# A change to a kernel

A Trainium2 kernel in Tile for eight cores. Each change is traced through the code before it is run; then its result is given, and at the end why.

## The inputs

From the reference program:

~~~python
kernel_name = 'mk_adj_preln_d1_adj_r2_3ef6f4'
~~~

The reference program's inputs, by name, type and shape, before any split over the cores:

~~~text
x: bfloat16 [2048, 512]
adj: bfloat16 [2048, 2048]
L0_gnn_W1: bfloat16 [512, 64]
L0_gnn_W2: bfloat16 [64, 64]
L0_gnn_W3: bfloat16 [512, 64]
L0_gnn_U1_0: bfloat16 [512, 512]
L0_gnn_U1_1: bfloat16 [512, 512]
L0_gnn_U2_0: bfloat16 [512, 512]
L0_gnn_U2_1: bfloat16 [512, 512]
L0_gnn_gamma: bfloat16 [512]
L0_gnn_beta: bfloat16 [512]
~~~

## The kernel

This version passes the check below.

~~~python
import math
from concourse import mybir
from concourse.libnrt import PhysicalAddress, get_dma_mask_from_physical, logical_to_physical_core_id
from concourse.masks import make_identity
F32 = mybir.dt.float32
BF16 = mybir.dt.bfloat16
ALU = mybir.AluOpType
ACTF = mybir.ActivationFunctionType
AX = mybir.AxisListType
N = 2048
D = 512
DA = 64
EPS = 1e-5
NIT = 10
NE = 7
ND = 1408
NC = 1536
FLOOR = 0.0999 / N
KW = 130
CUT = 320
GROUPS = [list(range(8))]
def input_shard_spec():
    rows = (("core_a", "core_b", "hbm"), None)
    return {"x": rows, "adj": rows}
def kernel(tc, ins, outs):
    nc = tc.nc
    x, adj, out = ins["x"], ins["adj"], outs[0]
    V, S, G, T = nc.vector, nc.scalar, nc.gpsimd, nc.tensor
    SYNC = mybir.DependencyInfo(mybir.DependencyClass.Sync, mybir.DependencyReason.DATA)
    E = mybir.EngineType
    with (
        tc.sbuf_pool(name="const", bufs=1) as cp,
        tc.sbuf_pool(name="work", bufs=2) as wp,
        tc.sbuf_pool(name="tiny", bufs=4) as tp,
        tc.psum_pool(name="psL", bufs=3) as psL,
        tc.psum_pool(name="psT", bufs=2) as psT,
        tc.manual_schedule(engines={E.PE, E.DVE, E.Activation, E.Pool}),
    ):
        def acc_tile(shape):
            return psL.tile(shape, F32, name="pl")
        def tr_tile(shape, dt=BF16):
            return psT.tile(shape, dt, name="pt")
        S.preload_act_table_set("natural_log_exp_and_others")
        warm_src = cp.tile([128, 512], BF16, name="warm_src")
        V.memset(warm_src[:], 0.0)
        x_sb = cp.tile([128, 2, D], BF16, name="x_sb")
        for t in range(2):
            nc.sync.dma_start(out=x_sb[:, t, :], in_=x[t * 128 : (t + 1) * 128, :])
        W1 = cp.tile([128, 4, DA], BF16, name="W1")
        WKQ = cp.tile([128, 4, 2 * DA], BF16, name="WKQ")
        W2 = cp.tile([DA, DA], BF16, name="W2")
        nc.sync.dma_start(out=WKQ[:, :, :DA], in_=ins["L0_gnn_W3"][:, :].rearrange("(k p) m -> p k m", p=128))
        nc.sync.dma_start(out=W1[:], in_=ins["L0_gnn_W1"][:, :].rearrange("(k p) m -> p k m", p=128))
        nc.sync.dma_start(out=W2[:], in_=ins["L0_gnn_W2"][:, :])
        gam = cp.tile([128, D], BF16, name="gam")
        bet = cp.tile([128, D], BF16, name="bet")
        ident = cp.tile([128, 128], BF16, name="ident")
        make_identity(nc, ident[:])
        eps_t = cp.tile([128, 1], F32, name="eps_t")
        G.memset(eps_t[:], EPS)
        ones = cp.tile([128, 128], BF16, name="ones")
        G.memset(ones[:], 1.0)
        oF = [[cp.tile([128, m, D], BF16, name="oF%d%d" % (t, m)) for m in (3, 4)] for t in range(2)]
        for o in oF[0] + oF[1]:
            G.memset(o[:], 0.0)
        def warm(src, count, wid=512):
            if count < 1:
                return
            pt = acc_tile([128, 512])
            for _ in range(count):
                T.matmul(pt[:, :wid], lhsT=src[:, :128], rhs=src[:, :wid], start=True, stop=True)
        def copy(eng, dst, src):
            if eng == "v":
                V.tensor_copy(out=dst, in_=src)
            else:
                S.activation(out=dst, in_=src, func=ACTF.Copy)
        def gather(dst, src, pat):
            with tc.collective(replica_groups=GROUPS, shared_outs=[dst], sems=1) as cc:
                (recv,) = cc.sems
                inc = cc.remote_dma_broadcast_einops(dst, src, remote_sem=recv, repeat=pat)
                cc.wait_inc(recv, inc, acquire=[dst])
        def rstd_of(mv, tag):
            rstd = wp.tile([128, 1], F32, name="rstd_" + tag)
            S.activation(out=rstd[:], in_=mv[:, 1:2], func=ACTF.Ln, bias=eps_t[:], scale=1.0)
            S.activation(out=rstd[:], in_=rstd[:], func=ACTF.Exp, scale=-0.5)
            return rstd
        warm(warm_src, 9)
        h = cp.tile([128, 2, D], BF16, name="h")
        hT = cp.tile([128, 4, 256], BF16, name="hT")
        w1t = cp.tile([DA, 4, 128], BF16, name="w1t")
        def bn(src, tag):
            st = wp.tile([128, 6], F32, name="st_" + tag)
            V.bn_stats(out=st[:], in_=src)
            return st
        def aggr(st, tag):
            mv = wp.tile([128, 2], F32, name="mv_" + tag)
            V.bn_aggr(out=mv[:], in_=st[:])
            return mv
        mv0 = aggr(bn(x_sb[:, 0, :], "a"), "a")
        mv1 = aggr(bn(x_sb[:, 1, :], "a"), "a")
        rstd0 = rstd_of(mv0, "a")
        rstd1 = rstd_of(mv1, "a")
        hn = wp.tile([128, D], BF16, name="hn")
        V.tensor_scalar(out=hn[:], in0=x_sb[:, 0, :], scalar1=mv0[:, 0:1], scalar2=rstd0[:], op0=ALU.subtract, op1=ALU.mult)
        nmr = wp.tile([128, 1], F32, name="nmr")
        V.tensor_scalar(out=nmr[:], in0=mv1[:, 0:1], scalar1=rstd1[:], scalar2=-1.0, op0=ALU.mult, op1=ALU.mult)
        V.tensor_scalar(out=h[:, 0, :], in0=hn[:], scalar1=0.0, scalar2=None, op0=ALU.max)
        S.activation(out=h[:, 1, :], in_=x_sb[:, 1, :], func=ACTF.Relu, scale=rstd1[:], bias=nmr[:])
        pw = tr_tile([DA, 4, 128])
        for k in range(4):
            T.transpose(pw[:, k, :], W1[:, k, :], ident[:])
        copy("v", w1t[:], pw[:])
        def transp(src2, dst, t):
            pt = tr_tile([128, 4, 128])
            for k in range(4):
                T.transpose(pt[:, k, :], src2[:, t, k * 128 : (k + 1) * 128], ident[:])
            return lambda eng: copy(eng, dst[:, :, t * 128 : (t + 1) * 128], pt[:])
        def proj(lo, eng):
            dst = cp.tile([DA, 256], BF16, name="pj%d" % lo)
            pk = acc_tile([DA, 256])
            for k in range(4):
                T.matmul(pk[:], lhsT=WKQ[:, k, lo : lo + DA], rhs=hT[:, k, :], start=(k == 0), stop=(k == 3))
            copy(eng, dst[:], pk[:])
            return dst
        adjT = cp.tile([128, 16, 256], BF16, name="adjT")
        warm(warm_src, 1)
        transp(h, hT, 0)("v")
        pw2 = acc_tile([128, 4, DA])
        for k in range(4):
            T.matmul(pw2[:, k, :], lhsT=w1t[:, k, :], rhs=W2[:], start=True, stop=True)
        copy("v", WKQ[:, :, DA:], pw2[:])
        transp(h, hT, 1)("s")
        kt = cp.tile([DA, 2, 128], BF16, name="kt")
        KT0 = [cp.tile([DA, 8, 128], BF16, name="KT0%d" % t) for t in range(2)]
        def key(t):
            pk = acc_tile([DA, 128])
            for k in range(4):
                T.matmul(pk[:], lhsT=WKQ[:, k, :DA], rhs=hT[:, k, t * 128 : (t + 1) * 128], start=(k == 0), stop=(k == 3))
            copy("v", kt[:, t, :], pk[:])
        hF = cp.tile([128, 16, D], BF16, name="hF")
        kqF = cp.tile([128, 16, KW], BF16, name="kqF")
        shared = [KT0[0][:], KT0[1][:], hF[:], kqF[:]]
        first_cc = tc.collective(replica_groups=GROUPS, shared_outs=shared, sems=4)
        cc = first_cc.__enter__()
        def share(i, src, pat):
            inc = cc.remote_dma_broadcast_einops(shared[i], src, remote_sem=cc.sems[i], repeat=pat)
            cc.wait_inc(cc.sems[i], inc, acquire=[shared[i]])
        key(0)
        share(0, kt[:, 0, :], "R p f -> S p R f")
        key(1)
        share(1, kt[:, 1, :], "R p f -> S p R f")
        share(2, h[:], "R p t d -> S p (R t) d")
        qt = proj(DA, "v")
        kq = cp.tile([128, 2, KW], BF16, name="kq")
        G.memset(kq[:], 1.0)
        lnf = cp.tile([128, 1], F32, name="lnf")
        G.memset(lnf[:, 0:1], 0.5 * math.log(FLOOR))
        tab = cp.tile([128, 2, NIT + 1], F32, name="tab")
        for n in range(NIT):
            G.memset(tab[:, 0, n : n + 1], 0.5 ** (n + 1))
            G.memset(tab[:, 1, n : n + 1], -(0.5 ** (n + 1)))
        G.memset(tab[:, 0, NIT : NIT + 1], 0.5 ** NIT)
        G.memset(tab[:, 1, NIT : NIT + 1], 0.0)
        def rows_kq(t, e):
            pk = tr_tile([128, 128], F32)
            for k in range(4):
                T.matmul(pk[:], lhsT=hT[:, k, t * 128 : (t + 1) * 128], rhs=WKQ[:, k, :], start=(k == 0), stop=(k == 3))
            copy(e, kq[:, t, :128], pk[:])
        def half_logits(qt, t, rhs):
            pl = acc_tile([128, 1024])
            for b in range(2):
                T.matmul(pl[:, b * 512 : (b + 1) * 512], lhsT=qt[:, t * 128 : (t + 1) * 128], rhs=rhs(b), start=True, stop=True)
            return pl
        class Row:
            def __init__(self, key):
                self.lead = key[1] == "0"
                self.P = cp.tile([128, N], BF16, name="P" + key[1])
                self.mx = wp.tile([128, 2], F32, name="mx")
                self.f = wp.tile([128, 1], F32, name="f")
                self.nm = [None, None]
                self.ss = wp.tile([128, 2], F32, name="ss")
                self.stot = wp.tile([128, 1], F32, name="stot")
                self.w = wp.tile([128, 1], F32, name="w")
                self.fac = wp.tile([128, 2, NIT + 1], F32, name="fac")
                self.df = wp.tile([128, NIT + 1], F32, name="df")
                self.th = wp.tile([128, 1], F32, name="th")
                self.lim = wp.tile([128, 1], F32, name="lim")
                self.half = [None, None]
            def max(self, c):
                r = V.reduce_max(out=self.mx[:, c : c + 1], in_=self.half[c][:], axis=AX.X)
                self.nm[c] = wp.tile([128, 1], F32, name="nm%d" % c)
                return V.tensor_scalar(out=self.nm[c][:], in0=self.mx[:, c : c + 1], scalar1=self.mx[:, 0:1], scalar2=-1.0, op0=ALU.max, op1=ALU.mult)
            def exp(self, c):
                S.activation(out=self.P[:, c * 1024 : (c + 1) * 1024], in_=self.half[c][:], func=ACTF.Exp,
                             bias=self.nm[c][:], scale=1.0, accum_out=self.ss[:, c : c + 1])
            def factor(self):
                S.activation(out=self.f[:], in_=self.mx[:, 0:1], func=ACTF.Exp, bias=self.nm[1][:], scale=1.0)
            def rescale(self):
                V.tensor_scalar(out=self.P[:, :1024], in0=self.P[:, :1024], scalar1=self.f[:], scalar2=None, op0=ALU.mult)
            def start(self):
                S.activation(out=self.w[:], in_=self.ss[:, 0:1], func=ACTF.Ln, scale=self.f[:], bias=self.ss[:, 1:2])
                S.activation(out=self.th[:], in_=self.w[:], func=ACTF.Exp, scale=0.5, bias=lnf[:, 0:1])
            def factors(self):
                S.activation(out=self.fac[:], in_=tab[:], func=ACTF.Exp, scale=self.w[:])
                G.tensor_tensor(out=self.df[:], in0=self.fac[:, 1, :], in1=self.fac[:, 0, :], op=ALU.subtract)
            def limits(self):
                G.tensor_scalar(out=self.w[:], in0=self.w[:], scalar1=math.log(FLOOR), scalar2=None, op0=ALU.add)
                G.tensor_scalar(out=self.stot[:], in0=self.ss[:, 0:1], scalar1=self.f[:], scalar2=self.ss[:, 1:2], op0=ALU.mult, op1=ALU.add)
                G.tensor_scalar(out=self.lim[:], in0=self.stot[:], scalar1=0.1, scalar2=None, op0=ALU.mult)
            def act(self, nd=ND, slack=True):
                self.nd = nd
                self.rl = tp.tile([128, 1], F32, name="rl")
                self.sg = tp.tile([128, 1], F32, name="sg")
                ja = wp.tile([128, N - 1280], BF16, name="ja")
                jb = wp.tile([128, N - 1280], BF16, name="jb")
                S.activation(out=jb[:, : N - nd], in_=self.P[:, nd:], func=ACTF.Sign, bias=self.th[:], scale=-1.0, accum_out=self.sg[:])
                S.activation(out=ja[:, : N - nd], in_=self.P[:, nd:], func=ACTF.Relu, bias=self.th[:], scale=-1.0, accum_out=self.rl[:])
                if not slack:
                    return
                u = tp.tile([128, 1], F32, name="u")
                G.tensor_scalar(out=u[:], in0=self.sg[:], scalar1=float(N - nd), scalar2=self.th[:], op0=ALU.add, op1=ALU.mult)
                self.u2 = tp.tile([128, 1], F32, name="u2")
                G.tensor_scalar(out=self.u2[:], in0=u[:], scalar1=-0.5, scalar2=self.lim[:], op0=ALU.mult, op1=ALU.add)
            def dve(self, cols):
                jv = wp.tile([128, N], BF16, name="jv")
                self.dr = tp.tile([128, 1], F32, name="dr")
                V.scalar_tensor_tensor(out=jv[:, :cols], in0=self.P[:, :cols], scalar=self.th[:], in1=self.P[:, :cols],
                                       op0=ALU.is_lt, op1=ALU.mult, accum_out=self.dr[:])
            def act_count(self, keep=False):
                self.sg = tp.tile([128, 1], F32, name="sg")
                self.room = tp.tile([128, 1], F32, name="room")
                self.jb = jb = cp.tile([128, 512], BF16, name="jw%d" % keep) if keep else wp.tile([128, N - 1280], BF16, name="jb")
                S.activation(out=jb[:, : N - NC], in_=self.P[:, NC:], func=ACTF.Sign, bias=self.th[:], scale=-1.0, accum_out=self.sg[:])
            def act_room(self):
                S.activation(out=self.room[:], in_=self.sg[:], func=ACTF.Identity, bias=self.goal[:], scale=-0.5)
            def dve_sum(self, op, dst):
                jv = wp.tile([128, N], BF16, name="jv")
                V.tensor_scalar(out=jv[:, :NC], in0=self.P[:, :NC], scalar1=self.th[:], scalar2=None, op0=op, op1=ALU.add, accum_out=dst[:])
            def turn(self, n):
                col = lambda name: tp.tile([128, 1], F32, name=name)
                c1, g, m1, t1, room, s, rt = (col(name) for name in ("c1", "g", "m1", "t1", "room", "s", "rt"))
                self.dve_sum(ALU.is_lt, c1)
                self.act(NC, False)
                S.activation(out=g[:], in_=self.sg[:], func=ACTF.Identity, scale=0.5, bias=c1[:])
                self.dve_sum(ALU.min, m1)
                yield
                G.tensor_scalar(out=t1[:], in0=g[:], scalar1=0.5 * (N - NC) - NC, scalar2=self.th[:], op0=ALU.add, op1=ALU.mult)
                G.tensor_scalar(out=room[:], in0=self.rl[:], scalar1=t1[:], scalar2=self.lim[:], op0=ALU.subtract, op1=ALU.add)
                self.dr = m1
                self.upd(n, room)
                self.goal = col("goal")
                yield
                V.tensor_tensor(out=s[:], in0=room[:], in1=m1[:], op=ALU.subtract)
                V.reciprocal(out=rt[:], in_=self.th[:])
                yield
                S.activation(out=self.goal[:], in_=s[:], func=ACTF.Identity, scale=rt[:], bias=g[:])
            def count(self):
                self.dr = tp.tile([128, 1], F32, name="dr")
                self.dve_sum(ALU.is_lt, self.dr)
            def slack(self):
                u3 = tp.tile([128, 1], F32, name="u3")
                G.tensor_tensor(out=u3[:], in0=self.u2[:], in1=self.rl[:], op=ALU.add)
                return u3
            def upd(self, n, room, eng=G):
                q = tp.tile([128, 1], F32, name="q")
                eng.tensor_scalar(out=q[:], in0=self.dr[:], scalar1=room[:], scalar2=self.df[:, n + 1 : n + 2], op0=ALU.is_le, op1=ALU.mult)
                eng.tensor_scalar(out=self.th[:], in0=q[:], scalar1=self.fac[:, 0, n + 1 : n + 2], scalar2=self.th[:], op0=ALU.add, op1=ALU.mult)
        class Filler:
            def __init__(self, gen):
                self.gen, self.pend, self.cols = gen(self), [], ND
            def later(self, d, fn, cols=ND):
                p = [d, fn, cols]
                self.pend.append(p)
                return p
            def done(self, p):
                while any(p is o for o in self.pend):
                    yield 1
            def slot(self, hold=False):
                for p in self.pend:
                    p[0] = max(p[0] - 1, hold)
                due = [p for p in self.pend if p[0] <= 0]
                self.pend = [p for p in self.pend if p[0] > 0]
                self.cols = max([p[2] for p in due], key=lambda c: abs(c - ND), default=ND)
                for p in due:
                    p[1]()
                if self.gen is not None and next(self.gen, 0) == 0:
                    self.gen = None
            def flush(self):
                while self.gen is not None or self.pend:
                    self.slot()
        def step(r, n, fill=None, hot=False, acted=False):
            nd = fill.cols if fill is not None else ND
            if n < NE - 1:
                if not acted:
                    r.act(nd)
                r.dve(nd)
                r.upd(n, r.slack())
            elif n < NE:
                r.rest = r.turn(n)
                next(r.rest)
                next(r.rest)
            else:
                r.act_count(hot)
                if n == NE:
                    next(r.rest)
                    next(r.rest, None)
                r.count()
                r.act_room()
                if not r.lead or n < NIT - 1:
                    r.upd(n, r.room)
            if fill is not None:
                fill.slot(n == NE - 1)
                if hot:
                    warm(r.jb, hot)
        def search(rows, fill, level):
            a, b = rows
            fill.cols = ND
            step(b, 0, fill, acted=True)
            for n in range(1, NIT):
                step(a, n, fill, 7 if n == NIT - 2 else 0)
                if n == NIT - 1:
                    level(True)
                step(b, n, fill)
            fill.flush()
        def mm(po, AT, t, X, at, js, first=0, last=15, cols=slice(None)):
            for j in js:
                T.matmul(po, lhsT=AT[:, j, t * 128 : (t + 1) * 128], rhs=X[:, at(j), cols], start=(j == first), stop=(j == last))
        def halves(ca, cb, heat, first, own, ahead, mid=(lambda: None,) * 3):
            ca.compare(0)
            ca.compare(1)
            ca.product(0)
            ca.compare(2)
            cb.level()
            ca.product(1)
            ahead(heat[0])
            ca.compare(3)
            ca.product(2)
            ca.product(3)
            ahead(heat[1])
            cb.spread()
            own()
            cb.compare(0)
            cb.compare(1)
            ca.sum(4)
            cb.product(0)
            first()
            ahead(heat[2])
            cb.compare(2)
            cb.product(1)
            ahead(heat[3])
            cb.compare(3)
            mid[0]()
            cb.product(2)
            mid[1]()
            cb.product(3)
            mid[2]()
            cb.sum(4)
        class Cut:
            def __init__(self, r, AT, t, po, X, sums=None):
                self.ms, self.due, self.cols = {}, [], slice(None)
                self.r, self.AT, self.t, self.po, self.X, self.sums = r, AT, t, po, X, sums
            def level(self, decide=False):
                r = self.r
                self.pt = pt = tr_tile([128, 128], F32)
                dg = [wp.tile([128, 128], BF16, name="dg%d" % i) for i in range(1 + decide)]
                if decide:
                    step = wp.tile([128, 128], BF16, name="step")
                    for d, f in ((step, r.df), (dg[0], r.fac[:, 0, :])):
                        V.tensor_scalar(out=d[:], in0=ident[:], scalar1=r.th[:], scalar2=f[:, NIT : NIT + 1], op0=ALU.mult, op1=ALU.mult)
                    V.scalar_tensor_tensor(out=dg[1][:], in0=r.dr[:].to_broadcast([128, 128]), scalar=r.room[:], in1=step[:], op0=ALU.is_le, op1=ALU.mult)
                else:
                    S.activation(out=dg[0][:], in_=ident[:], func=ACTF.Copy, scale=r.th[:])
                for i, d in enumerate(dg):
                    T.matmul(pt[:], lhsT=ones[:], rhs=d[:], start=(i == 0), stop=(i == decide))
                if decide:
                    warm(warm_src, 3)
            def spread(self, eng="s"):
                self.thb = wp.tile([128, 128], BF16, name="thb")
                copy(eng, self.thb[:], self.pt[:])
            def part(self, c):
                return self.AT[:, c * 4 : c * 4 + 4, self.t * 128 : (self.t + 1) * 128]
            def compare(self, c):
                self.ms[c] = wp.tile([128, 4, 128], BF16, name="m")
                V.tensor_tensor(out=self.ms[c][:], in0=self.part(c), in1=self.thb[:].unsqueeze(1).to_broadcast([128, 4, 128]), op=ALU.is_ge)
            def product(self, c):
                V.tensor_tensor(out=self.part(c), in0=self.ms[c][:], in1=self.part(c), op=ALU.mult)
                self.mul(c)
            def mul(self, c):
                mm(self.po, self.AT, self.t, self.X, at1, range(4 * c, 4 * c + 4), cols=self.cols)
                if self.sums is not None:
                    two = tp.tile([128, 2, 128], BF16, name="two%d" % self.t)
                    G.tensor_tensor(out=two[:], in0=self.part(c)[:, 0:2], in1=self.part(c)[:, 2:4], op=ALU.add)
                    self.due = self.due + [(two, c)]
            def sum(self, n):
                for two, c in self.due[:n]:
                    for i in range(2):
                        T.matmul(self.sums, lhsT=two[:, i], rhs=ones[:, 0:1], start=(c == 0 and i == 0), stop=(c == 3 and i == 1))
                self.due = self.due[n:]
        at0 = lambda j: j
        at1 = lambda j: (j % 8) * 2 + j // 8
        def prep(r, early=False):
            a, b = r
            if not early:
                b.exp(0)
            a.factor()
            a.exp(1)
            last = b.max(1)
            a.rescale()
            if not early:
                b.factor()
                b.rescale()
            a.start()
            a.dve(N)
            if early:
                b.factor()
                b.exp(0)
                b.rescale()
            b.exp(1)
            b.start()
            a.limits()
            a.factors()
            a.upd(0, a.lim)
            b.limits()
            b.act(ND)
            b.factors()
            return last
        ra, rb = Row("00"), Row("01")
        k0 = lambda t: (lambda b: KT0[t][:, 4 * b : 4 * b + 4, :])
        ra.half[0] = half_logits(qt, 0, k0(0))
        ra.half[1] = half_logits(qt, 0, k0(1))
        rb.half[0] = half_logits(qt, 1, k0(0))
        ra.max(0)
        ra.exp(0)
        rows_kq(0, "s")
        rows_kq(1, "s")
        share(3, kq[:], "R p t d -> S p (R t) d")
        first_cc.__exit__(None, None, None)
        ra.max(1)
        rb.max(0)
        rb.half[1] = half_logits(qt, 1, k0(1))
        prep((ra, rb), True)
        for t in range(2):
            turned = nc.sync.dma_start_transpose(out=adjT[:, :, t * 128 : (t + 1) * 128], in_=adj[t * 128 : (t + 1) * 128, :])
        U = {}
        late = []
        for nm in ("U1_1", "U2_1", "U1_0", "U2_0"):
            U[nm] = cp.tile([128, 4, D], BF16, name=nm)
            late.append(nc.sync.dma_start(out=U[nm][:], in_=ins["L0_gnn_" + nm][:, :].rearrange("(k p) m -> p k m", p=128)))
        late.append(nc.sync.dma_start(out=gam[:], in_=ins["L0_gnn_gamma"][:].unsqueeze(0).to_broadcast([128, D])))
        late.append(nc.sync.dma_start(out=bet[:], in_=ins["L0_gnn_beta"][:].unsqueeze(0).to_broadcast([128, D])))
        for i in late:
            tc.add_manual_dep(i.ins, turned.ins.name, SYNC, reason="the neighbours' columns first")
        rs = cp.tile([128, 2], F32, name="rs")
        rsum = cp.tile([128, 2], F32, name="rsum")
        Xf1 = cp.tile([128, 2, D], BF16, name="Xf1")
        Xf1T = cp.tile([128, 4, 256], BF16, name="Xf1T")
        wv = cp.tile([128, 2, D], BF16, name="wv")
        wF = cp.tile([128, 16, D], BF16, name="wF")
        def scaled(dst, po, sc):
            return lambda: S.activation(out=dst, in_=po[:], func=ACTF.Copy, scale=sc)
        def proj_mm(po, XT, t, Wt, first=True, last=True):
            for k in range(4):
                T.matmul(po[:], lhsT=XT[:, k, t * 128 : (t + 1) * 128], rhs=Wt[:, k, :], start=(first and k == 0), stop=(last and k == 3))
        def fill0(f):
            warm(rb.P, 8)
            pr = acc_tile([128, 2])
            for t in range(2):
                for j in range(16):
                    T.matmul(pr[:, t : t + 1], lhsT=adjT[:, j, t * 128 : (t + 1) * 128], rhs=ones[:, 0:1], start=(j == 0), stop=(j == 15))
            def norm():
                V.tensor_scalar(out=rsum[:], in0=pr[:], scalar1=1.0, scalar2=1e-12, op0=ALU.add, op1=ALU.max)
                V.reciprocal(out=rs[:], in_=rsum[:])
            f.later(2, norm)
            yield 1
            po, got, turned = {}, {}, {}
            def rows(t):
                po[t] = acc_tile([128, D])
                T.matmul(po[t][:], lhsT=ident[:], rhs=h[:, t, :], start=True, stop=False)
                for j in range(0, 16, 8):
                    mm(po[t][:], adjT, t, hF, at0, range(j, j + 8), first=-1)
                    if j:
                        got[t] = f.later(2, lambda: copy("s", Xf1[:, t, :], po[t][:]), 1536)
                    yield 1
            def turn(t):
                yield from f.done(got[t])
                e = transp(Xf1, Xf1T, t)
                turned[t] = f.later(2, lambda: e("v"), 1344)
            def out(t):
                yield from f.done(turned[t])
                po = acc_tile([128, D])
                proj_mm(po, Xf1T, t, U["U1_1"])
                turned[t] = f.later(1, scaled(wv[:, t, :], po, rs[:, t : t + 1]), 1568)
            yield from rows(0)
            yield from rows(1)
            yield from turn(0)
            yield 1
            yield from turn(1)
            yield from out(0)
            yield 1
            yield from out(1)
            yield from f.done(turned[1])
            gather(wF[:], wv[:], "R p t d -> S p (R t) d")
        AT0 = cp.tile([128, 16, 256], BF16, name="AT")
        nc.sync.dma_start_transpose(out=AT0[:, :, 0:128], in_=ra.P[:])
        nc.sync.dma_start_transpose(out=AT0[:, :, 128:256], in_=rb.P[:])
        f0 = Filler(fill0)
        pk = [acc_tile([128, KW]), None]
        cut = [Cut(r, AT0, t, pk[t] and pk[t][:], kqF) for t, r in enumerate((ra, rb))]
        search((ra, rb), f0, cut[0].level)
        cut[0].spread()
        kt1 = cp.tile([DA, 2, 128], BF16, name="kt1")
        qt1 = cp.tile([DA, 256], BF16, name="qt1")
        KT1 = [cp.tile([DA, 8, 128], BF16, name="KT1%d" % t) for t in range(2)]
        rows0 = (ra, rb)
        ra, rb = Row("10"), Row("11")
        ri0 = [cp.tile([128, 1], F32, name="ri0%d" % t) for t in range(2)]
        kq1 = [cp.tile([128, 128], BF16, name="kq1%d" % t) for t in range(2)]
        xb = cp.tile([128, 2, D], F32, name="xb")
        def kq_cols(t, e):
            pt = tr_tile([DA, 2, 128])
            T.transpose(pt[:, 0, :], kq1[t][:, :DA], ident[:])
            T.transpose(pt[:, 1, :], kq1[t][:, DA:], ident[:])
            copy(e, kt1[:, t, :], pt[:, 0, :])
            copy("s", qt1[:, t * 128 : (t + 1) * 128], pt[:, 1, :])
            gather(KT1[t][:], kt1[:, t, :], "R p f -> S p R f")
        def scale_kq(t):
            V.reciprocal(out=ri0[t][:], in_=pk[t][:, 128:129])
            V.tensor_scalar(out=kq1[t][:], in0=pk[t][:, :128], scalar1=ri0[t][:], scalar2=None, op0=ALU.mult)
        k1 = lambda t: (lambda b: KT1[t][:, 4 * b : 4 * b + 4, :])
        def second():
            for t in range(2):
                G.tensor_tensor(out=xb[:, t, :], in0=x_sb[:, t, :], in1=bet[:], op=ALU.add)
            pk[1] = acc_tile([128, KW])
            cut[1].po = pk[1][:]
        def exchange():
            scale_kq(0)
            kq_cols(0, "s")
        px = [acc_tile([128, D])]
        done = []
        def ahead(n):
            js = list(range(16))[len(done) :][:n]
            done.extend(js)
            mm(px[0][:], AT0, 0, hF, at1, js)
        halves(cut[0], cut[1], (3, 3, 2, 2), exchange, second, ahead)
        ra.half[0] = half_logits(qt1, 0, k1(0))
        scale_kq(1)
        ra.max(0)
        kq_cols(1, "s")
        ahead(4)
        ra.exp(0)
        up = [cp.tile([128, 1], F32, name="up%d" % t) for t in range(2)]
        di = [[cp.tile([128, 128], BF16, name="di%d%d" % (t, i)) for i in range(2)] for t in range(2)]
        for t in range(2):
            d = wp.tile([128, 128], F32, name="d")
            G.tensor_scalar(out=d[:], in0=ident[:], scalar1=rsum[:, t : t + 1], scalar2=None, op0=ALU.mult)
            G.tensor_copy(out=di[t][0][:], in_=d[:])
            G.tensor_tensor(out=di[t][1][:], in0=d[:], in1=di[t][0][:], op=ALU.subtract)
            G.tensor_tensor(out=up[t][:], in0=ri0[t][:], in1=rsum[:, t : t + 1], op=ALU.mult)
        rb.half[0] = half_logits(qt1, 1, k1(0))
        rb.max(0)
        ahead(16)
        Xa1 = cp.tile([128, 2, D], BF16, name="Xa1")
        S.activation(out=Xa1[:, 0, :], in_=px[0][:], func=ACTF.Copy, scale=up[0][:])
        ra.half[1] = half_logits(qt1, 0, k1(1))
        ra.max(1)
        rb.half[1] = half_logits(qt1, 1, k1(1))
        prep((ra, rb))
        px.append(tr_tile([128, D], F32))
        mm(px[1][:], AT0, 1, hF, at1, range(16))
        base = cp.tile([128, 2, D], F32, name="base")
        vv = cp.tile([128, 2, D], BF16, name="vv")
        vF = cp.tile([128, 16, D], BF16, name="vF")
        Xa1T = cp.tile([128, 4, 256], BF16, name="Xa1T")
        def fill1(f):
            def own(po, t):
                for i in range(2):
                    T.matmul(po[:], lhsT=di[t][i][:], rhs=h[:, t, :], start=(i == 0), stop=False)
                proj_mm(po, Xf1T, t, U["U1_0"], first=False, last=False)
                proj_mm(po, Xa1T, t, U["U2_0"], first=False, last=False)
                T.matmul(po[:], lhsT=ident[:], rhs=wv[:, t, :], start=False, stop=False)
            turned = []
            got = f.later(1, scaled(Xa1[:, 1, :], px[1], up[1][:]), 1568)
            for t in range(2):
                if t:
                    yield from f.done(got)
                e = transp(Xa1, Xa1T, t)
                turned.append(f.later(1, lambda e=e: e("v"), 1344))
                yield 1
            for t in range(2):
                yield from f.done(turned[t])
                po = acc_tile([128, D])
                proj_mm(po, Xa1T, t, U["U2_1"])
                sent = f.later(2, scaled(vv[:, t, :], po, rs[:, t : t + 1]), 1568)
                yield 1
            for t in range(2):
                po = acc_tile([128, D])
                own(po, t)
                yield 1
                if t == 0:
                    yield from f.done(sent)
                    gather(vF[:], vv[:], "R p t d -> S p (R t) d")
                for j in range(0, 16, 8):
                    mm(po[:], adjT, t, wF, at0, range(j, j + 8), first=-1)
                    yield 1
                put = scaled(base[:, t, :], po, rs[:, t : t + 1])
                if t == 0:
                    f.later(2, put, 1568)
            f.last = put
        AT1 = cp.tile([128, 16, 256], BF16, name="AT")
        nc.sync.dma_start_transpose(out=AT1[:, :, 0:128], in_=ra.P[:])
        nc.sync.dma_start_transpose(out=AT1[:, :, 128:256], in_=rb.P[:])
        f1 = Filler(fill1)
        cut = [Cut(r, AT1, t, None, vF) for t, r in enumerate((ra, rb))]
        search((ra, rb), f1, cut[0].level)
        cut[0].spread()
        f1.last()
        def to_root(cc, t, src):
            for arm in tc.SwitchCoreId([E.Pool], n=128):
                rank = arm.logical % 8
                phys = [logical_to_physical_core_id(arm.logical - rank + r, arm.node_id_4) for r in range(8)]
                mask = [get_dma_mask_from_physical(phys[r], phys[0]) for r in range(8)]
                if rank:
                    root = PhysicalAddress.from_phys(phys[0], node_id=arm.node_id_4)
                    cc.remote_dma(oF[t][rank > 3][:, (rank - 1) % 3 if rank < 4 else rank - 4, :], src[:], remote_sem=cc.sems[2 * t + (rank > 3)], pid=root.pnc, routing_id=root.rid, dma_engine_mask=mask[rank])
                else:
                    cc.wait_entry_barrier(synchronizes=[o[:] for o in oF[t]])
                    for g in range(2):
                        sl = slice(1, 4) if g == 0 else slice(4, 8)
                        cc.wait_inc(cc.sems[2 * t + g], sum(bin(m).count("1") for m in mask[sl]), acquire=[oF[t][g][:]])
        both = [acc_tile([128, 2, D]) for t in range(2)]
        sums = [p[:, 1, 0:1] for p in both]
        ri1 = [cp.tile([128, 1], F32, name="ri1%d" % t) for t in range(2)]
        y = [cp.tile([128, D], F32, name="y%d" % t) for t in range(2)]
        rest = acc_tile([128, D])
        parts = (slice(0, CUT), slice(CUT, D))
        po = [both[0][:, 0, :], both[1][:, 0, :CUT], rest[:, CUT:]]
        for t in range(2):
            cut[t].po, cut[t].sums = po[t], sums[t]
        cut[1].cols = parts[0]
        st = [wp.tile([128, 6], F32, name="st_b"), cp.tile([128, 2, 6], F32, name="st2")]
        o_sb = [cp.tile([128, D], BF16, name="o%d" % t) for t in range(2)]
        def inverse(t):
            V.reciprocal(out=ri1[t][:], in_=sums[t])
        def join(t, src, cols=slice(None)):
            V.scalar_tensor_tensor(out=y[t][:, cols], in0=src, scalar=ri1[t][:], in1=base[:, t, cols], op0=ALU.mult, op1=ALU.add)
        def centre(t, mv):
            V.scalar_tensor_tensor(out=y[t][:], in0=y[t][:], scalar=mv[:, 0:1], in1=gam[:], op0=ALU.subtract, op1=ALU.mult)
        def close(t, rstd):
            V.scalar_tensor_tensor(out=o_sb[t][:], in0=y[t][:], scalar=rstd[:], in1=xb[:, t, :], op0=ALU.mult, op1=ALU.add)
        def ship(cc, t):
            to_root(cc, t, o_sb[t])
            rows = out[:, :].rearrange("(r t p) d -> p t r d", t=2, p=128)[:, t]
            nc.scalar.dma_start(out=rows[:, 0], in_=o_sb[t][:])
            nc.sync.dma_start(out=rows[:, 1:4], in_=oF[t][0][:])
            nc.sync.dma_start(out=rows[:, 4:], in_=oF[t][1][:])
        halves(cut[0], cut[1], (0, 0, 0, 0), lambda: None, lambda: None, lambda n: None,
               (lambda: inverse(0), lambda: join(0, po[0]), lambda: V.bn_stats(out=st[0][:], in_=y[0][:])))
        mm(po[2], AT1, 1, vF, at1, range(16), cols=parts[1])
        inverse(1)
        with tc.collective(replica_groups=GROUPS, shared_outs=[o[:] for p in oF for o in p], sems=4) as cc:
            mv = aggr(st[0], "b")
            rstd = rstd_of(mv, "b")
            centre(0, mv)
            join(1, po[1], parts[0])
            close(0, rstd)
            V.bn_stats(out=st[1][:, 0, :], in_=y[1][:, parts[0]])
            ship(cc, 0)
            join(1, po[2], parts[1])
            V.bn_stats(out=st[1][:, 1, :], in_=y[1][:, parts[1]])
            mv = aggr(st[1], "b")
            rstd = rstd_of(mv, "b")
            centre(1, mv)
            close(1, rstd)
            ship(cc, 1)
~~~

## The check

Each version is built for the chip and then run in the instruction-level simulator with its race detector on. The run must end, and the outputs must be finite and agree with the reference within bounds. A version can fail by a data race, a semaphore race, a deadlock, NaN or inf, wrong values, a read of memory that it has not written, or a refusal by the build. The simulator fills memory that was never written with NaN and refuses most reads of bytes that still belong to an earlier tile. Tile gives a tile its slot at its first write; tiles of one tag take their slots in the order in which the code first writes them, while other ready work may be reordered; a deadlock over slots is found when the kernel is built.

## Change 1, to the kernel above

~~~diff
--- before.py
+++ after.py
@@ -17,7 +17,7 @@
 NC = 1536
 FLOOR = 0.0999 / N
 KW = 130
-CUT = 320
+CUT = 192
 GROUPS = [list(range(8))]
 def input_shard_spec():
     rows = (("core_a", "core_b", "hbm"), None)
@@ -153,6 +153,8 @@
         qt = proj(DA, "v")
         kq = cp.tile([128, 2, KW], BF16, name="kq")
         G.memset(kq[:], 1.0)
+        vF = cp.tile([128, 16, D + 2], BF16, name="vF")
+        G.memset(vF[:, :, D:], 1.0)
         lnf = cp.tile([128, 1], F32, name="lnf")
         G.memset(lnf[:, 0:1], 0.5 * math.log(FLOOR))
         tab = cp.tile([128, 2, NIT + 1], F32, name="tab")
@@ -325,7 +327,7 @@
         def mm(po, AT, t, X, at, js, first=0, last=15, cols=slice(None)):
             for j in js:
                 T.matmul(po, lhsT=AT[:, j, t * 128 : (t + 1) * 128], rhs=X[:, at(j), cols], start=(j == first), stop=(j == last))
-        def halves(ca, cb, heat, first, own, ahead, mid=(lambda: None,) * 3):
+        def halves(ca, cb, heat, first, own, ahead):
             ca.compare(0)
             ca.compare(1)
             ca.product(0)
@@ -341,7 +343,6 @@
             own()
             cb.compare(0)
             cb.compare(1)
-            ca.sum(4)
             cb.product(0)
             first()
             ahead(heat[2])
@@ -349,12 +350,32 @@
             cb.product(1)
             ahead(heat[3])
             cb.compare(3)
+            cb.product(2)
+            cb.product(3)
+        def last_halves(ca, cb, mid):
+            ca.compare(0)
+            ca.compare(1)
+            ca.product(0)
+            ca.compare(2)
+            cb.level()
+            ca.product(1)
+            ca.compare(3)
+            ca.product(2)
+            ca.product(3)
+            cb.spread()
+            cb.compare(0)
+            cb.compare(1)
+            cb.compare(3)
+            cb.product(0, mul=False)
+            cb.product(3, G, False)
+            cb.compare(2)
+            ca.sum(4)
+            cb.mul(0)
+            cb.product(1)
             mid[0]()
             cb.product(2)
             mid[1]()
-            cb.product(3)
-            mid[2]()
-            cb.sum(4)
+            cb.mul(3)
         class Cut:
             def __init__(self, r, AT, t, po, X, sums=None):
                 self.ms, self.due, self.cols = {}, [], slice(None)
@@ -382,9 +403,10 @@
             def compare(self, c):
                 self.ms[c] = wp.tile([128, 4, 128], BF16, name="m")
                 V.tensor_tensor(out=self.ms[c][:], in0=self.part(c), in1=self.thb[:].unsqueeze(1).to_broadcast([128, 4, 128]), op=ALU.is_ge)
-            def product(self, c):
-                V.tensor_tensor(out=self.part(c), in0=self.ms[c][:], in1=self.part(c), op=ALU.mult)
-                self.mul(c)
+            def product(self, c, eng=V, mul=True):
+                eng.tensor_tensor(out=self.part(c), in0=self.ms[c][:], in1=self.part(c), op=ALU.mult)
+                if mul:
+                    self.mul(c)
             def mul(self, c):
                 mm(self.po, self.AT, self.t, self.X, at1, range(4 * c, 4 * c + 4), cols=self.cols)
                 if self.sums is not None:
@@ -569,7 +591,6 @@
         mm(px[1][:], AT0, 1, hF, at1, range(16))
         base = cp.tile([128, 2, D], F32, name="base")
         vv = cp.tile([128, 2, D], BF16, name="vv")
-        vF = cp.tile([128, 16, D], BF16, name="vF")
         Xa1T = cp.tile([128, 4, 256], BF16, name="Xa1T")
         def fill1(f):
             def own(po, t):
@@ -598,7 +619,7 @@
                 yield 1
                 if t == 0:
                     yield from f.done(sent)
-                    gather(vF[:], vv[:], "R p t d -> S p (R t) d")
+                    gather(vF[:, :, :D], vv[:], "R p t d -> S p (R t) d")
                 for j in range(0, 16, 8):
                     mm(po[:], adjT, t, wF, at0, range(j, j + 8), first=-1)
                     yield 1
@@ -628,15 +649,14 @@
                         sl = slice(1, 4) if g == 0 else slice(4, 8)
                         cc.wait_inc(cc.sems[2 * t + g], sum(bin(m).count("1") for m in mask[sl]), acquire=[oF[t][g][:]])
         both = [acc_tile([128, 2, D]) for t in range(2)]
-        sums = [p[:, 1, 0:1] for p in both]
+        sums = [both[0][:, 1, 0:1], both[1][:, 0, D - CUT : D - CUT + 1]]
         ri1 = [cp.tile([128, 1], F32, name="ri1%d" % t) for t in range(2)]
         y = [cp.tile([128, D], F32, name="y%d" % t) for t in range(2)]
         rest = acc_tile([128, D])
-        parts = (slice(0, CUT), slice(CUT, D))
-        po = [both[0][:, 0, :], both[1][:, 0, :CUT], rest[:, CUT:]]
-        for t in range(2):
-            cut[t].po, cut[t].sums = po[t], sums[t]
-        cut[1].cols = parts[0]
+        parts = (slice(CUT, D), slice(0, CUT))
+        po = [both[0][:, 0, :], both[1][:, 0, : D - CUT], rest[:, :CUT]]
+        cut[0].po, cut[0].sums, cut[0].cols = po[0], sums[0], slice(0, D)
+        cut[1].po, cut[1].cols = both[1][:, 0, : D - CUT + 1], slice(CUT, D + 1)
         st = [wp.tile([128, 6], F32, name="st_b"), cp.tile([128, 2, 6], F32, name="st2")]
         o_sb = [cp.tile([128, D], BF16, name="o%d" % t) for t in range(2)]
         def inverse(t):
@@ -653,14 +673,14 @@
             nc.scalar.dma_start(out=rows[:, 0], in_=o_sb[t][:])
             nc.sync.dma_start(out=rows[:, 1:4], in_=oF[t][0][:])
             nc.sync.dma_start(out=rows[:, 4:], in_=oF[t][1][:])
-        halves(cut[0], cut[1], (0, 0, 0, 0), lambda: None, lambda: None, lambda n: None,
-               (lambda: inverse(0), lambda: join(0, po[0]), lambda: V.bn_stats(out=st[0][:], in_=y[0][:])))
+        last_halves(cut[0], cut[1], (lambda: inverse(0), lambda: join(0, po[0])))
         mm(po[2], AT1, 1, vF, at1, range(16), cols=parts[1])
-        inverse(1)
+        V.bn_stats(out=st[0][:], in_=y[0][:])
         with tc.collective(replica_groups=GROUPS, shared_outs=[o[:] for p in oF for o in p], sems=4) as cc:
             mv = aggr(st[0], "b")
             rstd = rstd_of(mv, "b")
             centre(0, mv)
+            inverse(1)
             join(1, po[1], parts[0])
             close(0, rstd)
             V.bn_stats(out=st[1][:, 0, :], in_=y[1][:, parts[0]])
~~~

### Trace

1. The hunks in order.
 - `CUT` goes from 320 to 192.
 - `vF` is created early in `cp` as `[128, 16, D + 2]`, and `G.memset(vF[:, :, D:], 1.0)` fills its last two columns. The later creation of `vF` is removed.
 - `halves` loses `mid`, `ca.sum(4)` and `cb.sum(4)`.
 - A new `last_halves` has another order of compares and products. It touches tag `m` of `wp`, `part(c)` of `AT1`, and the PSUM groups.
 - `product` gains `eng` and `mul`.
 - The gather destination becomes `vF[:, :, :D]`.
 - `sums`, `parts`, `po` and the `cols` of both cuts change. `cut[1].sums` is no longer set, so it stays None.
 - The final call uses `last_halves` with two `mid` entries. `bn_stats` for row 0 moves after the `po[2]` matmuls, and `inverse(1)` moves after `centre(0, mv)`.

2. `vF` size and writers. The growth is 16 × 2 × 2 = 64 bytes per partition, and `cp` holds its tiles throughout, so the earlier creation itself adds no space. Columns 512 and 513 are written locally by the Pool memset. Columns 0 to 511 are written by the gather from all cores. The two ranges share no byte, so an early remote arrival does not overwrite the memset's columns. The readers use `X[:, at(j), cols]` with stop at most 513, so column 513 is never read. Column 512 is covered by the memset, which Tile tracks on `vF`. Closed.

3. Gather shape. `vv` is `[128, 2, 512]`, and the pattern `"R p t d -> S p (R t) d"` wants `[128, 16, 512]`, which `vF[:, :, :D]` is. The rows are now 514 elements apart, with 512 contiguous per row. The builder of the broadcast is not printed, so how it treats a padded destination cannot be settled line by line. The access keeps partitions in dim 0 and a contiguous last dim, which is the form that the Trainium skill's DMA page asks for. No fault shows.

4. `halves` without `sum`. The remaining call is the layer 0 one, where the cuts are built with `sums=None`. `mul` then adds nothing to `due`, so `sum(4)` looped over an empty list. The removal changes nothing there.

5. PSUM layout. `both[t]` is `[128, 2, 512]` F32, two banks of 2 KiB. `po[0]` fills bank 0 of `both[0]`, and `sums[0]` is in its bank 1. For row 1, `cols = slice(192, 513)` gives 321 columns into `both[1][:, 0, :321]`, with the row sum in column `D - CUT` = 320. That is one accumulation group in one bank, with 321 ≤ 512. `po[1]` is columns 0 to 319 and matches `parts[0]` = 192..511. `rest[:, :192]` matches `parts[1]` = 0..191. The Trainium skill's PSUM page says a first matmul clears the bits of the whole bank. No second group is open in any of these banks, so no partial sum is lost.

6. Start and stop order for `cb`. `mm` starts at j = 0 and stops at j = 15. `last_halves` issues `cb.mul(0)`, then `product(1)` with its mul, `product(2)` with its mul, then `cb.mul(3)`. The j order is 0-3, 4-7, 8-11, 12-15, so the group opens and closes properly. `ca.sum(4)` comes after all four `ca` products, so `due` holds four pairs. The pairs are read from tag `two0` in `tp` with four slots, which fits exactly.

7. Pool product. `cb.product(3, G, False)` reads `self.ms[3]` and `part(3)`, both in SBUF, and writes `part(3)`. GpSimd is barred from PSUM, and none of these operands is there. The later PE read waits on Pool through Tile.

8. Slots of tag `m`. `compare` runs `self.ms[c] = wp.tile([128, 4, 128], BF16, name="m")`, and `wp` is `tc.sbuf_pool(name="work", bufs=2)`. All masks of both cuts therefore share two slots, A and B. The question is whether the new order ever has three masks live.

9. Trips for `ca`: compare(0) takes A and compare(1) takes B. product(0) reads A, its last reader, so A is freed. compare(2) takes A, product(1) frees B, compare(3) takes B, product(2) frees A and product(3) frees B. There are never more than two live. Both slots are free when `cb` begins.

10. Trips for `cb`, from the new lines:
 `cb.compare(0)` takes A.
 `cb.compare(1)` takes B.
 `cb.compare(3)` makes its first write and needs a third slot.
 The readers of A and B are `cb.product(0, mul=False)`, the line after, and `cb.product(1)`, several lines later. So `compare(3)` waits for the release of A, which needs `product(0)` to have run.

11. Can `product(0)` run first? `compare` issues on `V`, and `product(0, mul=False)` uses the default `eng=V`. Both are on the same Vector queue. The context is `tc.manual_schedule(engines={E.PE, E.DVE, E.Activation, E.Pool})`, which names DVE, so its instructions keep the order in which the code writes them. `product(0)` stands behind `compare(3)` on that queue, and `compare(3)` stands behind `product(0)` for its slot. The Trainium skill's tensor-engine page states that VectorE's queue is strict FIFO, so no chip reordering rescues it. That is a cycle. Had DVE been left to the scheduler, `product(0)` would be ready work and could be moved ahead. The printed set of engines removes that way out.

12. Comparison with the old sequence. `cb.compare(0)`, `cb.compare(1)`, `cb.product(0)`, `cb.compare(2)`, `cb.product(1)`, `cb.compare(3)` never had more than two live masks, so two slots sufficed. The new sequence would also hold masks 1, 2 and 3 around `cb.compare(2)`: slots of 1 and 3 are live, and 2 needs the slot of 0 or of 3. This second place would be satisfiable after `product(0)`, but the first is not.

13. Remaining places. `bn_stats` of `y[0]` follows `mid[1]`, which is `join(0, po[0])`, and `mid[0]` is `inverse(0)`, placed after `ca.sum(4)`. The PE queue has `ca.sum` before `cb.mul(0)`, so `inverse(0)` has its producer. `inverse(1)` precedes `join(1, po[1], parts[0])`, which reads `ri1[1]`. `bn_stats` parts are 320 and 192 wide, only in the other order, and both are written by the matching `join`. No fault here.

14. Weighing. The data flow, the row sum through the ones column and the PSUM groups all hold. The certain fault is the third live mask of tag `m` in a two-slot pool, with the freeing product behind the waiting compare on one ordered queue. Slot deadlocks are found when the kernel is built, so this is met before any simulated instruction. The forecast is a deadlock at build. The one doubt is whether manual scheduling might let the ready product pass the waiting compare.

Verdict before the run: it deadlocks (chance of passing: 4 in 100).

### Result

The version deadlocked.

~~~text
concourse.bass_interp.DeadlockException: Deadlock detected!
Tile m_1528 (needed by I-1529, InstTensorTensor from kernel.py::405) is waiting for a slot of tag 'm' (without tag= or offset=, a tile's tag is its name) of pool 'work' (bufs=2); all of that tag's slots are held by m_1524, m_1526.
If the tiles on a line above must be live at the same time, raise bufs= for their tag or give some of them another tag.
Core 0, ins I-1530, InstTensorTensor from kernel.py::407 deadlocked waiting for instruction I-1529, InstTensorTensor from kernel.py::405 to start in instruction I-1530
Core 0, ins I-1531, InstTensorTensor from kernel.py::407 deadlocked waiting for instruction I-1529, InstTensorTensor from kernel.py::405 to complete in instruction I-1531
Core 0, ins I-1533, InstTensorTensor from kernel.py::405 deadlocked waiting for instruction I-1529, InstTensorTensor from kernel.py::405 to start in instruction I-1533
Core 0, ins I-1533, InstTensorTensor from kernel.py::405 deadlocked waiting for instruction I-1530, InstTensorTensor from kernel.py::407 to start in instruction I-1533
Core 0, ins I-1542, InstMatmult from kernel.py::329 deadlocked waiting for instruction I-1530, InstTensorTensor from kernel.py::407 to complete in instruction I-1542
Core 0, ins I-1543, InstMatmult from kernel.py::329 deadlocked waiting for instruction I-1530, InstTensorTensor from kernel.py::407 to complete in instruction I-1543
Core 0, ins I-1543, InstMatmult from kernel.py::329 deadlocked waiting for instruction I-1542, InstMatmult from kernel.py::329 to start in instruction I-1543
Core 0, ins I-1544, InstMatmult from kernel.py::329 deadlocked waiting for instruction I-1543, InstMatmult from kernel.py::329 to start in instruction I-1544
Core 0, ins I-1545, InstMatmult from kernel.py::329 deadlocke
~~~

## Trying a fix

Steps 10 and 11 found it: m_1528 is the mask of `cb.compare(3)`, I-1529; m_1524 and m_1526 are masks 0 and 1; I-1530 is `cb.product(0, mul=False)`. A repair must free a slot before each third mask; moving `cb.compare(1)` down does so within two slots.

~~~diff
--- before.py
+++ after.py
@@ -365,8 +365,8 @@
             cb.spread()
             cb.compare(0)
-            cb.compare(1)
             cb.compare(3)
             cb.product(0, mul=False)
             cb.product(3, G, False)
+            cb.compare(1)
             cb.compare(2)
             ca.sum(4)
~~~

Masks 0 and 3 now take the two slots. `product(0)` frees one for mask 1, and the Pool's `product(3)` frees the other for mask 2; neither reader stands behind the compare that waits for it. The PE order is unchanged and no space is added. The remaining risk is what the deadlock hid, chiefly the gather into the padded `vF` beside its locally written ones columns. That weighs less than the closed cycle. Chance of passing: 83 in 100.

The patched version passed the check.

The run confirms that moving `cb.compare(1)` breaks the cycle and that the padded gather passes beside it; the patched version was not run on a chip. The patch cures the fault. In it `cb.compare(2)` must wait for the Pool product of mask 3. "A repair must free a slot before each third mask" is too strong: a third slot for tag `m`, in `compare`, would be another place to mend.

## Why change 1 failed

Tiles of one tag share that tag's slots in the pool, as the message itself says. Where the slots are all held, the read that frees one must not be written behind the waiting first write on an engine kept in written order; `tc.manual_schedule` keeps the Vector engine so. Before the change, `cb.product(0)` stood before `cb.compare(2)` and `cb.product(1)` before `cb.compare(3)`, which protected both.

On a chip. The build stops while the instructions are being ordered, so no program exists and nothing reaches a chip.

The trace in hindsight. The forecast was right; steps 8 to 11 decided it. Step 12 names the wrong release for mask 2: with two slots, mask 3 would already have taken the slot of mask 0, so `cb.compare(2)` would wait for `cb.product(3, G, False)`, which runs on the Pool engine. Step 13 is wrong in "only in the other order": the widths are 320 and then 192 in both versions, and it is the column ranges that change places; its finding of no fault stands. Step 11 rested on the ordering meaning of `manual_schedule`, whose definition is not printed; the message settles it. Step 3 left the padded gather open; the patched version keeps that gather and passes.

To carry over. When a change reorders producers and consumers of a rotating tag on an engine kept in written order, count the live tiles at each first write and compare with `bufs`; a freeing read written later on that engine cannot help.
